# A change to a kernel

A Trainium2 kernel in raw Bass. Each change is traced through the code before it is run; then its result is given, and at the end why.

## The inputs

From the reference program:

~~~python
kernel_name = 'mk_gnn_ffn_d1_gnn_r64_161b16'
~~~

The reference program's inputs, by name, type and shape:

~~~text
x: float32 [10000, 512]
src: int32 [2500]
dst: int32 [2500]
L0_gnn_Wq: float32 [512, 512]
L0_gnn_Wk: float32 [512, 512]
L0_gnn_Wv: float32 [512, 512]
L0_gnn_Wo: float32 [512, 512]
L0_gnn_ln1_g: float32 [512]
L0_gnn_ln1_b: float32 [512]
L0_gnn_ln2_g: float32 [512]
L0_gnn_ln2_b: float32 [512]
L0_gnn_W1: float32 [512, 32]
L0_gnn_b1: float32 [32]
L0_gnn_W2: float32 [32, 512]
L0_gnn_b2: float32 [512]
L0_ffn_w_up: float32 [32, 512]
L0_ffn_w_down: float32 [512, 32]
~~~

## The kernel

This version passes the check below. Parts that the changes do not touch are left out, as marked.

~~~python
import concourse.bass as bass
from concourse import mybir
from contextlib import ExitStack
def gnn_ffn_kernel(nc, x, src, dst, Wq, Wk, Wv, Wo, ln1_g, ln1_b, ln2_g, ln2_b, W1, b1, W2, b2, w_up, w_down, out):
    F32, F32R, BF16, I32 = mybir.dt.float32, mybir.dt.float32r, mybir.dt.bfloat16, mybir.dt.int32
    ALU, ACT, AX = mybir.AluOpType, mybir.ActivationFunctionType, mybir.AxisListType
    P = 128
    N, D = x.shape
    E = src.shape[0]
    H, FF = 8, W1.shape[1]
    KC = D // P
    ROWS = 2 * P
    NODE_UNITS = -(-N // ROWS)
    LAST_BASE = N - ROWS
    EDGE_UNITS = -(-E // ROWS)
    ETILES = 2 * EDGE_UNITS
    EPAD = EDGE_UNITS * ROWS
    UNITS = NODE_UNITS + EDGE_UNITS
    EPS = 1e-5
    MAGIC = 1.5 * 2.0 ** 23
    NEG = -3.0e38
    SKIP = 1 << 20
    MSTEP0 = 4
    MLEN = 3
    M_ITERS = EDGE_UNITS
    NSTEP0 = MSTEP0 + MLEN * (M_ITERS + 1)
    SET_G = 11
    LO = 32
    HP = LO + H
    F_ITERS = (EDGE_UNITS - 2) // 2
# ... lines 31 to 33 left out
    sb = lambda shape, dt=F32: es.enter_context(nc.sbuf_tensor(f"sb{next(serial)}", shape, dt))
    ps = lambda: es.enter_context(nc.psum_tensor(f"bank{next(serial)}", [P, 512], F32))
    sem = lambda name: es.enter_context(nc.semaphore(name))
    two = lambda shape, dt=F32: [sb(shape, dt), sb(shape, dt)]
    with es:
# ... lines 39 to 41 left out
        w1_sb, w1g, wd_raw = sb([P, KC, FF]), sb([P, KC, 3, FF]), sb([P, KC, FF])
        g1_bc, g2_bc, bln2_bc = sb([P, D]), sb([P, D]), sb([P, D])
        g1_col, bln1_col, b1_col, c1_col = sb([P, KC]), sb([P, KC]), sb([3 * FF, 1]), sb([3 * FF, 1])
        w2e = sb([3 * FF + 2, D], F32R)
# ... lines 46 to 52 left out
        headsel, headexp = sb([P, KC, HP]), sb([HP, KC, P], F32R)
        xin, xb, x1, res = (two([P, 2, D]) for _ in range(4))
        xn, xg1, s, sg, um, qm = (sb([P, 2, D]) for _ in range(6))
        junk = sb([P, 4, D], BF16)
        w2f, wu_raw, wu_t, w2lo = qm[0:3 * FF + 1, 0, :], qm[0:FF, 1, :], sg[0:FF, 0, :], sg[:, 1, :]
        brow = um[3 * FF:3 * FF + 1, 0, :]
        hexp = [x1[j][0:HP, 0, :].rearrange("h (k c) -> h k c", k=KC) for j in range(2)]
        xT, xqT = sb([P, KC, ROWS]), sb([P, KC, ROWS], BF16)
        hTe = two([3 * FF + 2, ROWS], F32R)
        hfull = sb([2 * FF, ROWS])
        q2, q2T = sb([P, 2, FF], BF16), sb([2 * FF, P], BF16)
        st, mv, tR, R, Rm = two([P, 2, 6]), two([P, 2, 2]), sb([P, 2]), two([P, 2]), two([P, 2])
        mvn = sb([P, 2])
        ssum, mneg, ss2, t2, r2 = two([P, 2]), two([P, 2]), two([P, 2]), sb([P, 2]), two([P, 2])
        xsum, m3neg, ss3, t3, r3 = two([P, 2]), two([P, 2]), two([P, 2]), sb([P, 2]), two([P, 2])
        am, amr, ainv, K, rs1 = sb([P, 2]), sb([P, 2]), sb([P, 2]), two([P, 2]), two([P, 2])
        h1, h2, h3 = (sb([P, 2, FF]) for _ in range(3))
        hmx, hmc, hinv, rs2 = sb([P, 2]), sb([P, 2]), sb([P, 2]), two([P, 2])
        eg = sb([P, 4, D])
        est, emv, etr, er, erm = sb([P, 4, 6]), sb([P, 4, 2]), sb([P, 4]), sb([P, 4]), sb([P, 4])
        emn = sb([P, 4])
        fr = sb([P, ETILES])
        hT = sb([P, 2, KC, ROWS])
        kq, prod, vS, wv = two([P, 2, ROWS]), sb([P, KC, ROWS]), sb([P, KC, ROWS]), two([P, ROWS])
        aT = sb([P, KC, EPAD + 1])
        dstrow_i = aT[0:HP, 0, :].bitcast(I32)
        mx, zz, dd, wc, rz = (sb([HP, ROWS + 1]), sb([HP, ROWS + 1]), sb([HP, 2, ROWS]), sb([HP, 2, ROWS]),
                              sb([HP, ROWS]))
        abf = dd
        ab = sb([HP, 2, ROWS], F32R)
        xg = [eg[:, 0:2, :], eg[:, 2:4, :]]
        y = hT[:, 0].rearrange("p k r -> p (k r)").rearrange("p (j d) -> p j d", j=2)
        aC = [hT[:, 1], wq_sb[:, :, 0:ROWS]]
        res_e = [t[:].rearrange("p k r -> p (k r)").rearrange("p (j d) -> p j d", j=2) for t in (prod, vS)]
        eidx, gidx, sidx = sb([P, 4], I32), two([P, 2], I32), two([P, 2], I32)
        TP, FB, SMQ, SMZ, EB = [ps(), ps()], [ps(), ps()], ps(), ps(), [ps(), ps()]
        wo_in, w_in, l_in, qkv_in, blo_in, set_v, set_g, set_pe, set_a = (sem(n) for n in ("wo_in", "w_in", "l_in", "qkv_in", "blo_in", "set_v", "set_g", "set_pe", "set_a"))
        xload = [sem("xload0"), sem("xload1")]
        odone = [sem("odone0"), sem("odone1")]
        sdone = [sem("sdone0"), sem("sdone1")]
        A_bn, A_mv, R_t, R_s = sem("A_bn"), sem("A_mv"), sem("R_t"), sem("R_s")
        xn_s, xg1_s, xb_s, hlo_s, lists_s = (sem(n) for n in ("xn_s", "xg1_s", "xb_s", "hlo_s", "lists_s"))
        xt_pe, xT_s, z_s, hT_s, f_s = (sem(n) for n in ("xt_pe", "xT_s", "z_s", "hT_s", "f_s"))
        s_s, mneg_s, sq2_s, t2_s, r2_s, sg_s = (sem(n) for n in (
            "s_s", "mneg_s", "sq2_s", "t2_s", "r2_s", "sg_s"))
        x1_s, m3neg_s, um_s, sq3_s, t3_s, r3_s = (sem(n) for n in (
            "x1_s", "m3neg_s", "um_s", "sq3_s", "t3_s", "r3_s"))
        F_c, K_s = sem("F_c"), sem("K_s")
        qm_s, xq_pe, xqT_s, up_s = sem("qm_s"), sem("xq_pe"), sem("xqT_s"), sem("up_s")
        G_c, G_d, q2_s, q2_pe, q2T_s, dn_s, res_s = (sem(n) for n in (
            "G_c", "G_d", "q2_s", "q2_pe", "q2T_s", "dn_s", "res_s"))
        egl, eb_s, emv_s, etr_s, er_s, eh_s = (sem(n) for n in ("egl", "eb_s", "emv_s", "etr_s", "er_s", "eh_s"))
        et_pe, hTe_s, qk_pe, kq_s, prod_s, e_pe = (sem(n) for n in ("et_pe", "eT_s", "qk_pe", "kq_s", "prod_s", "e_pe"))
        sm_c, dd_s, wc_s, abh_s, ab_s, v_pe, vS_s, bc_pe, wv_s, sc_s = (sem(n) for n in (
            "sm_c", "dd_s", "wc_s", "abh_s", "ab_s", "v_pe", "vS_s", "bc_pe", "wv_s", "sc_s"))
        xgl = [sem("xgl0"), sem("xgl1")]
        y_s, aC_s, o_pe = sem("y_s"), [sem("aC0_s"), sem("aC1_s")], sem("o_pe")
        eidx_s, gidx_s, sidx_s = sem("eidx_s"), sem("gidx_s"), sem("sidx_s")
        block = es.enter_context(nc.Block())
        def bc_rows(t, n):
            return t[:].unsqueeze(1).broadcast_to([P, n, D])
        def bc_last(t, n):
            return t[:].unsqueeze(2).broadcast_to([P, 2, n])
        def back(q, par, k):
            n = par - k
            return q + n // 2, n % 2
        def num(q, par):
            return 2 * q + par
        def at_least(eng, sm, value):
            if not (isinstance(value, int) and value <= 0):
                eng.wait_ge(sm, value)
        def m_step(h, r, t):
            c = MLEN * r + t
            return MSTEP0 // 2 + MLEN * h + c // 2, c % 2
        def live_at(step):
            return lambda k: 0 <= step - k < UNITS
        always = lambda k: True
        nothing = lambda: None
        @block.sync
        def _(sp):
# ... lines 133 to 135 left out
            def load(q, par, base):
                u = num(q, par)
                at_least(sp, xn_s, 2 * (u - 1))
                at_least(sp, xb_s, u - 1)
                sp.dma_start(xin[par][:], x[base, :].rearrange("(j p) d -> p j d", p=P)).then_inc(xload[par], 16)
            def store(q, par, lo):
                sp.wait_ge(res_s, 2 * num(q, par) + 2)
                for j in range(2):
                    sp.dma_start(out[lo(j), :], res[par][:, j, :]).then_inc(odone[par], 16)
# ... lines 145 to 147 left out
            load(0, 1, rows(0, 1))
            for t, v in ((w1_sb, mat(W1)), (g1_bc, ln1_g.partition_broadcast(P)), (g2_bc, ln2_g.partition_broadcast(P)),
                         (bln2_bc, ln2_b.partition_broadcast(P)), (g1_col, col(ln1_g)), (bln1_col, col(ln1_b)),
                         (wd_raw, mat(w_down)), (wu_raw, w_up)):
# ... lines 152 to 173 left out
            for step in range(MSTEP0):
                q, par = divmod(step + 2, 2)
                load(q, par, rows(q, par))
                if step >= 3:
                    q, par = divmod(step - 3, 2)
                    store(q, par, orow(q, par))
            with sp.Fori(MSTEP0 // 2, NODE_UNITS // 2 - 2) as i:
# ... lines 181 to 189 left out
            def load_aT(k):
                if k > 1:
                    sp.wait_ge(o_pe, 2 * (k - 1))
                sp.dma_start(aC[k % 2], aT[:, :, k * ROWS + 1:(k + 1) * ROWS + 1]).then_inc(aC_s[k % 2], 16)
# ... lines 194 to 197 left out
            for u in range(NODE_UNITS - 6, NODE_UNITS):
                q, par = divmod(u, 2)
                if u > NODE_UNITS - 6:
                    load_aT(u - (NODE_UNITS - 7))
# ... lines 202 to 209 left out
        def _(dve):
            V = nc.vector
            def edge_lists():
                dve.wait_ge(l_in, 16 * 7)
                V.tensor_tensor(sbias[:], dstrow_i[:, 1:EPAD + 1], dstrow_i[:, 0:EPAD], ALU.not_equal)
                V.tensor_tensor(notlast[:], nxt_i[:], dst_i[:], ALU.is_equal)
                V.tensor_scalar(gdst_i[:], dst_i[:], 0, None, ALU.max).then_inc(lists_s, 1)
                dve.wait_ge(lists_s, 1)
                V.memset(sbias[:, 0:1], 1.0)
                V.memset(aT[:, :, 0:1], 0.0).then_inc(sc_s, 4)
                V.tensor_scalar(notlast[:], notlast[:], float(SKIP), None, ALU.mult).then_inc(lists_s, 1)
                dve.wait_ge(lists_s, 2)
                V.tensor_scalar(sbias[:], sbias[:], NEG, None, ALU.mult)
                V.tensor_tensor(sct_i[:], notlast[:], gdst_i[:], ALU.add).then_inc(lists_s, 1)
            def stage_A(q, par):
                dve.wait_ge(xload[par], 16 * q + 16)
                for j in range(2):
                    V.bn_stats(st[par][:, j, :], xin[par][:, j, :]).then_inc(A_bn, 1)
            def aggregate(q, par):
                u = num(q, par)
                for j in range(2):
                    dve.wait_ge(A_bn, 2 * u + 1 + j)
                    dve.nop(nofuse=True)
                    V.bn_aggr(mv[par][:, j, :], st[par][:, j, :]).then_inc(A_mv, 1)
            def stage_A_edge(q, par, k):
                u = num(q, par)
                dve.wait_ge(xgl[par], 32 * (q - NODE_UNITS // 2) + 32)
                if not isinstance(k, int) or k > 0:
                    dve.wait_ge(xn_s, 2 * u)
                for j in range(2):
                    dve.wait_ge(o_pe, 2 * k + 1 + j)
                    V.scalar_tensor_tensor(y[:, j, :], xg[par][:, j, :], fr[:, bass.ds(2 * k + j, 1)], EB[j][:],
                                           ALU.mult, ALU.add).then_inc(y_s, 1)
                for j in range(2):
                    dve.wait_ge(y_s, 2 * k + 1 + j)
                    V.bn_stats(st[par][:, j, :], y[:, j, :]).then_inc(A_bn, 1)
            def stage_C(q, par, j):
                u = num(q, par)
                if j == 0:
                    dve.wait_ge(xg1_s, u + 1)
                    at_least(dve, sq2_s, 2 * u)
                dve.wait_ge(f_s, 2 * u + 1 + j)
                V.scalar_tensor_tensor(s[:, j, :], FB[j][:], 1.0, xg1[:, j, :], ALU.mult, ALU.add,
                                       accum_out=ssum[par][:, j:j + 1]).then_inc(s_s, 1)
            def s_mean(q, par):
                u = num(q, par)
                dve.wait_ge(s_s, 2 * u + 2)
                V.tensor_scalar(mneg[par][:], ssum[par][:], -1.0 / D, None, ALU.mult).then_inc(mneg_s, 1)
            def stage_D(q, par, j):
                u = num(q, par)
                if j == 0:
                    dve.wait_ge(mneg_s, u + 1)
                    at_least(dve, x1_s, 2 * u)
                V.scalar_tensor_tensor(sg[:, j, :], s[:, j, :], mneg[par][:, j:j + 1], g2_bc[:], ALU.add,
                                       ALU.mult).then_inc(sg_s, 1)
            def stage_E(q, par):
                u = num(q, par)
                dve.wait_ge(sg_s, 2 * u + 2)
                dve.wait_ge(r2_s, u + 1)
                dve.wait_ge(xb_s, u + 1)
                at_least(dve, res_s, 2 * (u - 1))
                for j in range(2):
                    V.scalar_tensor_tensor(x1[par][:, j, :], sg[:, j, :], r2[par][:, j:j + 1], xb[par][:, j, :],
                                           ALU.mult, ALU.add, accum_out=xsum[par][:, j:j + 1]).then_inc(x1_s, 1)
            def x1_mean(q, par):
                u = num(q, par)
                dve.wait_ge(x1_s, 2 * u + 2)
                V.tensor_scalar(m3neg[par][:], xsum[par][:], -1.0 / D, None, ALU.mult).then_inc(m3neg_s, 1)
            def stage_F1(q, par):
                u = num(q, par)
                dve.wait_ge(um_s, 2 * u + 2)
                V.tensor_reduce(am[:], um[:], AX.X, ALU.max, apply_absolute_value=True).then_inc(F_c, 1)
            def stage_F2(q, par, n):
                u = num(q, par)
                dve.wait_ge(F_c, 4 * u + n)
                if n == 1:
                    dve.wait_ge(r3_s, u + 1)
                    V.tensor_tensor(amr[:], am[:], r3[par][:], ALU.mult).then_inc(F_c, 1)
                elif n == 2:
                    V.tensor_scalar(amr[:], amr[:], EPS, None, ALU.max).then_inc(F_c, 1)
# ... lines 290 to 292 left out
                else:
                    V.scalar_tensor_tensor(K[par][:], ainv[:], 127.0, r3[par][:], ALU.mult, ALU.mult).then_inc(K_s, 1)
            def stage_G(q, par, n):
                u = num(q, par)
# ... lines 297 to 316 left out
                else:
                    dve.wait_ge(G_d, u + 1)
                    at_least(dve, q2_pe, u)
                    V.tensor_scalar(q2[:], h1[:], MAGIC, MAGIC, ALU.add, ALU.subtract).then_inc(q2_s, 1)
            def stage_H(q, par, edge):
                u = num(q, par)
                if edge:
                    at_least(dve, sidx_s, u - NODE_UNITS)
                else:
                    at_least(dve, odone[par], 32 * q)
                dest = (res_e if edge else res)[par]
                for j in range(2):
                    dve.wait_ge(dn_s, 2 * u + 1 + j)
                    V.scalar_tensor_tensor(dest[:, j, :], FB[j][:], rs2[par][:, j:j + 1], x1[par][:, j, :],
                                           ALU.mult, ALU.add).then_inc(res_s, 1)
            def hidden_low(q, par):
                u = num(q, par)
                dve.wait_ge(hT_s, 2 * u + 2)
                V.tensor_tensor(hTe[par][FF:2 * FF, :], hfull[FF:, :], hTe[par][FF:2 * FF, :].bitcast(F32),
                                ALU.subtract).then_inc(hlo_s, 1)
            def step(q, par, live=always, k=None, edge_result=False, gaps={}):
                gap = lambda name: gaps.get(name, nothing)()
                unit = lambda n: back(q, par, n)
                run = lambda n, stage, *a: stage(*unit(n), *a) if live(n) else None
                if k is None:
                    run(0, stage_A)
                    gap("stats")
                    run(4, stage_H, edge_result)
                    run(0, aggregate)
                else:
                    run(0, stage_A_edge, k)
                    run(0, aggregate)
                    run(4, stage_H, edge_result)
                gap("A")
                run(2, stage_E)
                run(1, hidden_low)
                run(2, x1_mean)
                gap("E")
                for n in (1, 2, 3):
                    run(3, stage_G, n)
                run(1, stage_C, 0)
                run(3, stage_G, 4)
                run(1, stage_C, 1)
                run(3, stage_G, 5)
                run(1, s_mean)
                run(3, stage_G, 6)
                gap("G6")
                run(3, stage_G, 7)
                gap("G7")
                run(3, stage_G, 8)
                run(2, stage_F1)
                gap("F1")
                run(1, stage_D, 0)
                run(2, stage_F2, 1)
                run(1, stage_D, 1)
                for n in (2, 3, 4):
                    run(2, stage_F2, n)
            def edge_stats(i):
                dve.wait_ge(egl, 64 * i + 64)
                for j in range(4):
                    V.bn_stats(est[:, j, :], eg[:, j, :]).then_inc(eb_s, 1)
                for j in range(4):
                    dve.wait_ge(eb_s, 4 * i + 1 + j)
                    dve.nop(nofuse=True)
                    V.bn_aggr(emv[:, j, :], est[:, j, :]).then_inc(emv_s, 1)
            def edge_exponents(i):
                c = 5 * i
                sbw = sbias[:, bass.ds(i * ROWS, ROWS)]
                e = SMZ[0:HP, 0:ROWS]
                dve.wait_ge(e_pe, i + 1)
                at_least(dve, ab_s, i)
                V.tensor_tensor_scan(mx[:, 1:], sbw, e, mx[:, 0:1], ALU.add, ALU.max).then_inc(sm_c, 1)
                dve.wait_ge(sm_c, c + 1)
                V.tensor_tensor(dd[:, 0, :], e, mx[:, 1:], ALU.subtract).then_inc(dd_s, 1)
                V.tensor_tensor(dd[:, 1, :], mx[:, 0:ROWS], mx[:, 1:], ALU.subtract).then_inc(sm_c, 1)
                dve.wait_ge(sm_c, c + 2)
                V.tensor_tensor(dd[:, 1, :], dd[:, 1, :], sbw, ALU.min).then_inc(dd_s, 1)
                V.tensor_copy(mx[:, 0:1], mx[:, ROWS:ROWS + 1])
            def edge_weights(i):
                c = 5 * i
                dve.wait_ge(wc_s, i + 1)
                V.tensor_tensor_scan(zz[:, 1:], wc[:, 1, :], wc[:, 0, :], zz[:, 0:1], ALU.mult,
                                     ALU.add).then_inc(sm_c, 1)
                dve.wait_ge(sm_c, c + 3)
                V.reciprocal(rz[:], zz[:, 1:])
                V.tensor_tensor(wc[:, 1, :], wc[:, 1, :], zz[:, 0:ROWS], ALU.mult).then_inc(sm_c, 1)
                dve.wait_ge(sm_c, c + 4)
                V.tensor_copy(zz[:, 0:1], zz[:, ROWS:ROWS + 1])
                V.tensor_tensor(abf[:], wc[:], rz[:].unsqueeze(1).broadcast_to([HP, 2, ROWS]),
                                ALU.mult).then_inc(sm_c, 1)
            def edge_low(i):
                dve.wait_ge(abh_s, i + 1)
                V.tensor_tensor(ab[LO:, :, :], abf[LO:, :, :], ab[LO:, :, :].bitcast(F32),
                                ALU.subtract).then_inc(ab_s, 1)
            def edge_weigh(i, m):
                dve.wait_ge(vS_s, 2 * i + 1 + m // 2)
                dve.wait_ge(bc_pe, 4 * i + 1 + m)
                V.tensor_tensor(wv[m % 2][:], EB[m % 2][:, 0:ROWS], vS[:, m, :], ALU.mult).then_inc(wv_s, 1)
            def edge_scan(i, m):
                dve.wait_ge(wv_s, 4 * i + 1 + m)
                V.tensor_tensor_scan(aT[:, m, bass.ds(i * ROWS + 1, ROWS)], EB[m % 2][:, ROWS:2 * ROWS], wv[m % 2][:],
                                     aT[:, m, bass.ds(i * ROWS, 1)], ALU.mult, ALU.add).then_inc(sc_s, 1)
# ... lines 419 to 470 left out
            for t in range(1, MSTEP0):
                step(*divmod(t, 2), live_at(t), gaps={"A": edge_lists if t == 1 else nothing})
            def m_body(h, r, first=False, last=False):
                i = 2 * h + r
                now = lambda f, *a: nothing if last else lambda: f(i, *a)
                before = lambda f, *a: nothing if first else lambda: f(i - 1, *a)
                seq = lambda *fs: lambda: [f() for f in fs]
                step(*m_step(h, r, 0), gaps={"E": now(edge_stats), "F1": before(edge_exponents)})
                step(*m_step(h, r, 1), gaps={"E": before(edge_weights), "F1": before(edge_low)})
                step(*m_step(h, r, 2), gaps={"stats": before(edge_weigh, 0), "A": before(edge_scan, 0),
                                             "E": seq(before(edge_weigh, 1), before(edge_weigh, 2),
                                                      before(edge_scan, 1), before(edge_scan, 2)),
                                             "G6": before(edge_weigh, 3), "G7": before(edge_scan, 3)})
            m_body(0, 0, first=True)
            m_body(0, 1)
# ... lines 486 to 489 left out
            for t in range(NSTEP0, NODE_UNITS):
                step(*divmod(t, 2))
            for t in range(NODE_UNITS, NODE_UNITS + 4):
                step(*divmod(t, 2), k=t - NODE_UNITS)
            with dve.Fori(2, F_ITERS) as i:
                for par in range(2):
                    step(NODE_UNITS // 2 + i, par, k=2 * i + par, edge_result=True)
            for t in range(UNITS - 2, UNITS + 4):
                step(*divmod(t, 2), live_at(t), k=t - NODE_UNITS, edge_result=True)
        @block.scalar
        def _(act):
            A = nc.scalar
            def normalise(q, par, edge):
                u = num(q, par)
                act.wait_ge(R_s, u + 1)
                at_least(act, xg1_s, u)
                at_least(act, xt_pe, 2 * u)
                rows = y if edge else xin[par]
                for j in range(2):
                    A.activation(xn[:, j, :], rows[:, j, :], ACT.Identity, bias=Rm[par][:, j:j + 1],
                                 scale=R[par][:, j:j + 1]).then_inc(xn_s, 1)
            def quantise(q, par):
                u = num(q, par)
                act.wait_ge(K_s, u + 1)
                at_least(act, xq_pe, 2 * u)
                for j in range(2):
                    A.activation(qm[:, j, :], um[:, j, :], ACT.Identity, bias=posmagic[:],
                                 scale=K[par][:, j:j + 1]).then_inc(qm_s, 1)
            def evict_xqT(q, par):
                u = num(q, par)
                at_least(act, up_s, u)
                for b in range(2):
                    act.wait_ge(xq_pe, 2 * u + 1 + b)
                    A.activation(xqT[:, 2 * b:2 * b + 2, :].rearrange("p k r -> p (k r)"), TP[b][:], ACT.Identity,
                                 bias=negmagic[:]).then_inc(xqT_s, 1)
            def square_s(q, par):
                u = num(q, par)
                act.wait_ge(mneg_s, u + 1)
                for j in range(2):
                    A.activation(junk[:, j, :], s[:, j, :], ACT.Square, bias=mneg[par][:, j:j + 1],
                                 accum_out=ss2[par][:, j:j + 1]).then_inc(sq2_s, 1)
            def centre_x1(q, par):
                u = num(q, par)
                act.wait_ge(m3neg_s, u + 1)
                for j in range(2):
                    A.activation(um[:, j, :], x1[par][:, j, :], ACT.Identity,
                                 bias=m3neg[par][:, j:j + 1]).then_inc(um_s, 1)
            def square_x1(q, par):
                act.wait_ge(m3neg_s, num(q, par) + 1)
                for j in range(2):
                    A.activation(junk[:, 2 + j, :], x1[par][:, j, :], ACT.Square, bias=m3neg[par][:, j:j + 1],
                                 accum_out=ss3[par][:, j:j + 1]).then_inc(sq3_s, 1)
            def evict_xT(q, par):
                u = num(q, par)
                at_least(act, z_s, u)
                for b in range(2):
                    act.wait_ge(xt_pe, 2 * u + 1 + b)
                    A.activation(xT[:, 2 * b:2 * b + 2, :].rearrange("p k r -> p (k r)"), TP[b][:],
                                 ACT.Copy).then_inc(xT_s, 1)
            def evict_q2T(q, par):
                act.wait_ge(q2_pe, num(q, par) + 1)
                at_least(act, dn_s, 2 * num(q, par))
                A.activation(q2T[:], SMQ[0:2 * FF, 64:64 + P // 2].bitcast(BF16), ACT.Copy).then_inc(q2T_s, 1)
            def relu(q, par):
                u = num(q, par)
                act.wait_ge(z_s, u + 1)
                at_least(act, f_s, 2 * (u - 1))
                at_least(act, hlo_s, u)
                A.activation(hTe[par][0:3 * FF, :], SMZ[0:3 * FF, 0:ROWS], ACT.Relu, bias=c1_col[:]).then_inc(hT_s, 1)
                A.activation(hfull[FF:, :], SMZ[FF:2 * FF, 0:ROWS], ACT.Relu, bias=c1_col[FF:2 * FF]).then_inc(hT_s, 1)
            def step(q, par, live=always, edge=False, gaps={}):
                gap = lambda name: gaps.get(name, nothing)()
                run = lambda n, stage, *a: stage(*back(q, par, n), *a) if live(n) else None
                gap("start")
                run(1, relu)
                gap("relu")
                run(3, evict_xqT)
                run(0, normalise, edge)
                gap("xn")
                run(2, square_x1)
                gap("sq3")
                run(2, centre_x1)
                gap("um")
                run(0, evict_xT)
                gap("xT")
                run(3, evict_q2T)
                gap("q2T")
                run(1, square_s)
                gap("sq2")
                run(2, quantise)
                gap("qm")
            def edge_norm(i):
                act.wait_ge(er_s, i + 1)
                for j in range(4):
                    A.activation(eg[:, j, :], eg[:, j, :], ACT.Identity, bias=erm[:, j:j + 1],
                                 scale=er[:, j:j + 1]).then_inc(eh_s, 1)
            def edge_hT(i, r):
                act.wait_ge(et_pe, 4 * i + 1 + r)
                A.activation(hT[:, r // 2, 2 * (r % 2):2 * (r % 2) + 2, :].rearrange("p k r -> p (k r)"),
                             EB[r % 2][:], ACT.Copy).then_inc(hTe_s, 1)
            def edge_kq(i, m):
                act.wait_ge(qk_pe, 4 * i + 1 + m)
                at_least(act, prod_s, 4 * i - 1 + m)
                A.activation(kq[m % 2][:].rearrange("p s r -> p (s r)"), EB[m % 2][:], ACT.Copy).then_inc(kq_s, 1)
            def edge_v(i, r):
                act.wait_ge(v_pe, 2 * i + 1 + r)
                A.activation(vS[:, 2 * r:2 * r + 2, :].rearrange("p k r -> p (k r)"), EB[r][:],
                             ACT.Copy).then_inc(vS_s, 1)
            def edge_exp(i):
                act.wait_ge(dd_s, 2 * i + 2)
                A.activation(wc[:].rearrange("p s r -> p (s r)"), dd[:].rearrange("p s r -> p (s r)"), ACT.Exp,
                             scale=float(D // H) ** -0.5).then_inc(wc_s, 1)
            def edge_high(i):
                act.wait_ge(sm_c, 5 * i + 5)
                at_least(act, bc_pe, 4 * i)
                A.activation(ab[:].rearrange("p s r -> p (s r)"), abf[:].rearrange("p s r -> p (s r)"),
                             ACT.Copy).then_inc(abh_s, 1)
            def weights():
                act.wait_ge(set_pe, 2)
                A.activation(wupT[:].rearrange("p k f -> p (k f)"), TP[0][:, 0:KC * FF // 2].bitcast(BF16), ACT.Copy)
                A.activation(wdT[:], TP[1][0:2 * FF, 0:D // 2].bitcast(BF16), ACT.Copy).then_inc(set_a, 1)
            for t in range(MSTEP0):
                step(*divmod(t, 2), live_at(t), gaps={"xn": weights if t == 0 else nothing})
            def m_body(h, r, first=False, last=False):
                i = 2 * h + r
                now = lambda f, *a: nothing if last else lambda: f(i, *a)
                before = lambda f, *a: nothing if first else lambda: f(i - 1, *a)
                seq = lambda *fs: lambda: [f() for f in fs]
                step(*m_step(h, r, 0), gaps={"start": before(edge_kq, 3), "um": before(edge_v, 0), "xT": now(edge_norm),
                                             "sq2": before(edge_v, 1), "qm": before(edge_exp)})
                step(*m_step(h, r, 1), gaps={"relu": seq(now(edge_hT, 0), now(edge_hT, 1)),
                                             "xn": seq(now(edge_hT, 2), now(edge_hT, 3)), "sq3": before(edge_high),
                                             "q2T": now(edge_kq, 0), "qm": now(edge_kq, 1)})
                step(*m_step(h, r, 2), gaps={"xT": now(edge_kq, 2)})
            m_body(0, 0, first=True)
            m_body(0, 1)
            with act.Fori(1, M_ITERS // 2) as h:
                m_body(h, 0)
                m_body(h, 1)
            m_body(M_ITERS // 2, 0, last=True)
            for t in range(NSTEP0, NODE_UNITS):
                step(*divmod(t, 2))
            with act.Fori(NODE_UNITS // 2, UNITS // 2) as i:
                for par in range(2):
                    step(i, par, edge=True)
            for t in range(UNITS, UNITS + 3):
                step(*divmod(t, 2), live_at(t))
        @block.gpsimd
        def _(pool):
            G = nc.gpsimd
            G.memset(ident[:], 0.0)
            G.memset(headsel[:], 0.0)
            for t in hexp:
                G.memset(t, 1.0)
            G.memset(posmagic[:], MAGIC).then_inc(set_g, 1)
            done = iter(range(1, SET_G))
            def select(t, compare_op, fill, base, pattern, channel_multiplier):
                pool.wait_ge(set_g, next(done))
                G.affine_select(out=t, in_=t, compare_op=compare_op, fill=fill, base=base, pattern=pattern,
                                channel_multiplier=channel_multiplier).then_inc(set_g, 1)
            select(ident[:], ALU.not_equal, 1.0, 0, [[-1, P]], 1)
            half = P // 2
            for r in range(2):
                for c in (0, LO):
                    select(headsel[r * half:(r + 1) * half, :, c:c + H], ALU.not_equal, 1.0, -r, [[-2, KC], [1, H]], 0)
            for c, t in enumerate(hexp):
                select(t, ALU.is_ge, 0.0, half * c * LO, [[P, KC], [1, P]], -half)
                select(t, ALU.is_ge, 0.0, half - 1 - half * c * LO, [[-P, KC], [-1, P]], half)
            pool.wait_ge(set_g, next(done))
            G.tensor_copy(ident_bf[:], ident[:]).then_inc(set_g, 1)
            def rows_scale(q, par, node):
                u = num(q, par)
                pool.wait_ge(A_mv, 2 * u + 2)
                pool.nop(nofuse=True)
                if node:
                    G.tensor_scalar(tR[:], mv[par][:, :, 1], 1.0 + EPS, EPS * EPS, ALU.mult, ALU.add).then_inc(R_t, 1)
                else:
                    G.tensor_scalar(tR[:], mv[par][:, :, 1], 1.0, EPS, ALU.mult, ALU.add).then_inc(R_t, 1)
                G.tensor_scalar(mvn[:], mv[par][:, :, 0], -1.0, 0.0, ALU.mult, ALU.add)
                pool.wait_ge(R_t, 2 * u + 1)
                G.tensor_tensor(R[par][:], tR[:], neghalf[:, 0:2], ALU.pow).then_inc(R_t, 1)
                pool.wait_ge(R_t, 2 * u + 2)
                G.tensor_tensor(Rm[par][:], mvn[:], R[par][:], ALU.mult).then_inc(R_s, 1)
            def add_b(q, par, rows):
                u = num(q, par)
                at_least(pool, x1_s, 2 * (u - 1))
                G.tensor_tensor(xb[par][:], rows[par][:], bc_rows(bln2_bc, 2), ALU.add).then_inc(xb_s, 1)
            def s_scale(q, par):
                u = num(q, par)
                pool.wait_ge(sq2_s, 2 * u + 2)
                pool.nop(nofuse=True)
                G.tensor_scalar(t2[:], ss2[par][:], 1.0 / D, EPS, ALU.mult, ALU.add).then_inc(t2_s, 1)
                pool.wait_ge(t2_s, u + 1)
                G.tensor_tensor(r2[par][:], t2[:], neghalf[:, 0:2], ALU.pow).then_inc(r2_s, 1)
            def gain1(q, par):
                u = num(q, par)
                pool.wait_ge(xn_s, 2 * u + 2)
                at_least(pool, s_s, 2 * u)
                G.tensor_tensor(xg1[:], xn[:], bc_rows(g1_bc, 2), ALU.mult).then_inc(xg1_s, 1)
            def x1_scale(q, par):
                u = num(q, par)
                pool.wait_ge(sq3_s, 2 * u + 2)
                pool.nop(nofuse=True)
                G.tensor_scalar(t3[:], ss3[par][:], 1.0 / D, EPS, ALU.mult, ALU.add).then_inc(t3_s, 1)
                pool.wait_ge(t3_s, u + 1)
                G.tensor_tensor(r3[par][:], t3[:], neghalf[:, 0:2], ALU.pow).then_inc(r3_s, 1)
            def step(q, par, live=always, k=None, gaps={}):
                gap = lambda name: gaps.get(name, nothing)()
                run = lambda n, stage, *a: stage(*back(q, par, n), *a) if live(n) else None
                gap("start")
                run(1, gain1)
                run(2, s_scale)
                run(0, rows_scale, k is None)
                gap("R")
                run(1, add_b, xin if k is None or k == 0 else xg)
                gap("b")
                run(2, x1_scale)
                gap("r3")
            def gather_edges(i):
                at_least(pool, et_pe, 4 * i)
                G.tensor_copy(eidx[:, 0:2], src_i[:, bass.ds(2 * i, 2)])
                G.tensor_copy(eidx[:, 2:4], gdst_i[:, bass.ds(2 * i, 2)]).then_inc(eidx_s, 1)
                pool.wait_ge(eidx_s, i + 1)
                pool.nop(nofuse=True)
                for t in range(4):
                    G.indirect_dma_start(eg[:, t, :], None, x[:, :],
                                         bass.IndirectOffsetOnAxis(ap=eidx[:, t:t + 1], axis=0)).then_inc(egl, 16)
            def edge_scale(i):
                pool.wait_ge(emv_s, 4 * i + 4)
                pool.nop(nofuse=True)
                G.tensor_scalar(emn[:], emv[:, :, 0], -1.0, 0.0, ALU.mult, ALU.add)
                G.tensor_scalar(etr[:], emv[:, :, 1], 1.0, EPS, ALU.mult, ALU.add).then_inc(etr_s, 1)
                pool.wait_ge(etr_s, 2 * i + 1)
                G.tensor_tensor(er[:], etr[:], neghalf[:], ALU.pow).then_inc(etr_s, 1)
                pool.wait_ge(etr_s, 2 * i + 2)
                G.tensor_copy(fr[:, bass.ds(2 * i, 2)], er[:, 2:4])
                G.tensor_tensor(erm[:], emn[:], er[:], ALU.mult).then_inc(er_s, 1)
            def edge_prod(i, m):
                pool.wait_ge(kq_s, 4 * i + 1 + m)
                at_least(pool, e_pe, i)
                G.tensor_tensor(prod[:, m, :], kq[m % 2][:, 0, :], kq[m % 2][:, 1, :], ALU.mult).then_inc(prod_s, 1)
            def gather_dst(par, k):
                G.tensor_copy(gidx[par][:], gdst_i[:, bass.ds(2 * k, 2)]).then_inc(gidx_s, 1)
                pool.wait_ge(gidx_s, k + 1)
                pool.nop(nofuse=True)
                for j in range(2):
                    G.indirect_dma_start(xg[par][:, j, :], None, x[:, :],
                                         bass.IndirectOffsetOnAxis(ap=gidx[par][:, j:j + 1], axis=0)
                                         ).then_inc(xgl[par], 16)
            def scatter(h, par):
                k = 2 * h + par
                pool.wait_ge(res_s, 2 * (NODE_UNITS + k) + 2)
                at_least(pool, sdone[1 - par], 32 * (h + par))
                G.tensor_copy(sidx[par][:], sct_i[:, bass.ds(2 * k, 2)]).then_inc(sidx_s, 1)
                pool.wait_ge(sidx_s, k + 1)
                pool.nop(nofuse=True)
                for j in range(2):
                    G.indirect_dma_start(out[:, :], bass.IndirectOffsetOnAxis(ap=sidx[par][:, j:j + 1], axis=0),
                                         res_e[par][:, j, :], None, bounds_check=N - 1,
                                         oob_is_err=False).then_inc(sdone[par], 16)
            pool.wait_ge(set_v, 4)
            step(0, 0, live_at(0))
            pool.wait_ge(set_v, 16)
            for t in range(1, MSTEP0):
                step(*divmod(t, 2), live_at(t))
            pool.wait_ge(lists_s, 3)
            gather_edges(0)
            def m_body(h, r, first=False, last=False, more=True):
                i = 2 * h + r
                now = lambda f, *a: nothing if last else lambda: f(i, *a)
                before = lambda f, *a: nothing if first else lambda: f(i - 1, *a)
                seq = lambda *fs: lambda: [f() for f in fs]
                step(*m_step(h, r, 0), gaps={"R": before(edge_prod, 2), "b": before(edge_prod, 3)})
                step(*m_step(h, r, 1), gaps={"start": now(edge_scale), "r3": now(edge_prod, 0)})
                step(*m_step(h, r, 2), gaps={"r3": seq((lambda: gather_edges(i + 1)) if more else nothing,
                                                       now(edge_prod, 1))})
            m_body(0, 0, first=True)
            m_body(0, 1)
            with pool.Fori(1, M_ITERS // 2 - 1) as h:
                m_body(h, 0)
                m_body(h, 1)
            m_body(M_ITERS // 2 - 1, 0)
            m_body(M_ITERS // 2 - 1, 1, more=False)
            m_body(M_ITERS // 2, 0, last=True, more=False)
            pool.wait_ge(et_pe, 4 * M_ITERS)
            gather_dst(0, 0)
            gather_dst(1, 1)
            for t in range(NSTEP0, NODE_UNITS):
                step(*divmod(t, 2))
            NH = NODE_UNITS // 2
            for k in range(EDGE_UNITS + 4):
                h, par = divmod(k, 2)
                def write():
                    if k == 4:
                        pool.wait_ge(odone[0], 32 * (NODE_UNITS // 2))
                        pool.wait_ge(odone[1], 32 * (NODE_UNITS // 2))
                    if k >= 4:
                        scatter(h - 2, par)
                def gather():
                    if 1 <= k < EDGE_UNITS - 1:
                        pool.wait_ge(xb_s, NODE_UNITS + k)
                        gather_dst(1 - par, k + 1)
                step(NH + h, par, live_at(NODE_UNITS + k), k=k, gaps={"b": gather, "r3": write})
            for par in range(2):
                pool.wait_ge(sdone[par], 32 * (EDGE_UNITS // 2))
        @block.tensor
        def _(pe):
            T = nc.tensor
# ... lines 798 to 814 left out
            def transpose_rows(rows, count):
                for b in range(2):
                    yield b
                    for kk in range(2):
                        k = 2 * b + kk
                        for j in range(2):
                            last = T.transpose(TP[b][:, kk * ROWS + j * P:kk * ROWS + (j + 1) * P],
                                               rows[:, j, k * P:(k + 1) * P], ident[:])
                    last.then_inc(count, 1)
            def transpose_xq(q, par):
                u = num(q, par)
                pe.wait_ge(qm_s, 2 * u + 2)
                for b in transpose_rows(qm, xq_pe):
                    pe.wait_ge(xT_s, 2 * min_unit(u + 2) + 1 + b)
            def up(q, par):
                u = num(q, par)
                pe.wait_ge(xqT_s, 2 * u + 2)
                at_least(pe, q2T_s, u)
                for j in range(2):
                    for k in range(KC):
                        last = T.matmul(SMQ[:, j * FF:(j + 1) * FF], xqT[:, k, j * P:(j + 1) * P], wupT[:, k, :],
                                        start=(k == 0), stop=(k == KC - 1))
                last.then_inc(up_s, 1)
            def transpose_x(q, par, quant):
                u = num(q, par)
                pe.wait_ge(xn_s, 2 * u + 2)
                for b in transpose_rows(xn, xt_pe):
                    if quant:
                        pe.wait_ge(xqT_s, 2 * (u - 3) + 1 + b)
                    else:
                        at_least(pe, xT_s, 2 * (u - 1) + 1 + b)
            def transpose_q2(q, par):
                u = num(q, par)
                pe.wait_ge(q2_s, u + 1)
                pe.nop(nofuse=True)
                T.transpose(SMQ[0:2 * FF, 64:64 + P // 2].bitcast(BF16), q2[:].rearrange("p j f -> p (j f)"),
                            ident_bf[:]).then_inc(q2_pe, 1)
            def hidden(q, par, scores):
                u = num(q, par)
                pe.wait_ge(xT_s, 2 * u + 2)
                at_least(pe, hT_s, 2 * u)
                if scores is not None:
                    pe.wait_ge(sm_c, 5 * scores + 2)
                for k in range(KC):
                    last = T.matmul(SMZ[0:3 * FF, 0:ROWS], w1g[:, k, :, :].rearrange("p c f -> p (c f)"), xT[:, k, :],
                                    start=(k == 0), stop=(k == KC - 1))
                last.then_inc(z_s, 1)
            def down(q, par):
                u = num(q, par)
                pe.wait_ge(q2T_s, u + 1)
                pe.wait_ge(s_s, 2 * min_unit(u + 2) + 2)
                for j in range(2):
                    T.matmul(FB[j][:], q2T[j * FF:(j + 1) * FF, :], wdT[j * FF:(j + 1) * FF, :], start=True,
                             stop=True).then_inc(dn_s, 1)
            def ffn(q, par, after_down):
                u = num(q, par)
                pe.wait_ge(hlo_s, u + 1)
                for j in range(2):
                    if after_down:
                        pe.wait_ge(res_s, 2 * (u - 3) + 1 + j)
                    else:
                        at_least(pe, s_s, 2 * (u - 1) + 1 + j)
                    T.matmul(FB[j][:], hTe[par][:, j * P:(j + 1) * P], w2e[:], start=True, stop=True).then_inc(f_s, 1)
            def min_unit(u):
                return min(u, UNITS - 1) if isinstance(u, int) else u
            def step(q, par, live=always, scores=None, gaps={}):
                gap = lambda name: gaps.get(name, nothing)()
                run = lambda n, stage, *a: stage(*back(q, par, n), *a) if live(n) else None
                run(1, hidden, scores)
                gap("z")
                run(3, transpose_xq)
                gap("xqT")
                run(3, up)
                gap("up")
                run(1, ffn, live(4))
                gap("f")
                run(0, transpose_x, live(3))
                gap("xT")
                run(3, transpose_q2)
                gap("q2T")
                run(3, down)
                gap("down")
            def edge_transpose(i, r):
                side, b = divmod(r, 2)
                pe.wait_ge(eh_s, 4 * i + (2 if side == 0 else 4))
                if r < 2:
# ... lines 901 to 909 left out
            def edge_qk(i, m, first):
                if m == 0:
                    pe.wait_ge(hTe_s, 4 * i + 4)
                elif m >= 2 and first:
                    pe.wait_ge(kq_s, 4 * i - 1 + m)
                elif m >= 2:
                    pe.wait_ge(sc_s, 4 * i + 1 + m)
                for side, w in ((0, wk_sb), (1, wq_sb)):
                    for k in range(KC):
                        last = T.matmul(EB[m % 2][:, side * ROWS:(side + 1) * ROWS], w[:, k, m * P:(m + 1) * P],
                                        hT[:, side, k, :], start=(k == 0), stop=(k == KC - 1))
                last.then_inc(qk_pe, 1)
            def edge_scores(g, q, par):
                pe.wait_ge(prod_s, 4 * g + 4)
                pe.wait_ge(hT_s, 2 * num(q, par))
                for m in range(KC):
                    last = T.matmul(SMZ[0:HP, 0:ROWS], headsel[:, m, :], prod[:, m, :], start=(m == 0), stop=(m == KC - 1))
                last.then_inc(e_pe, 1)
            def edge_v(g, r):
                pe.wait_ge(kq_s, 4 * g + 3 + r)
                for mm in range(2):
                    m = 2 * r + mm
                    for k in range(KC):
                        last = T.matmul(EB[r][:, mm * ROWS:(mm + 1) * ROWS], wv_sb[:, k, m * P:(m + 1) * P],
                                        hT[:, 0, k, :], start=(k == 0), stop=(k == KC - 1))
                last.then_inc(v_pe, 1)
            def edge_broadcast(g, m, last):
                if m == 0:
                    pe.wait_ge(ab_s, g + 1)
                if m < 2 and last:
                    pe.wait_ge(vS_s, 2 * g + 1 + m)
                elif m < 2:
                    pe.wait_ge(kq_s, 4 * g + 5 + m)
                else:
                    pe.wait_ge(sc_s, 4 * g + 3 + m)
                T.matmul(EB[m % 2][:], headexp[:, m, :], ab[:].rearrange("h s r -> h (s r)"), start=True,
                         stop=True).then_inc(bc_pe, 1)
            def edge_output(h, par, j):
                k = num(h, par)
                if j == 0:
                    pe.wait_ge(aC_s[par], 16 * h + 16)
                at_least(pe, y_s, 2 * (k - 1) + 1 + j)
                for c in range(KC):
                    last = T.matmul(EB[j][:], aC[par][:, c, j * P:(j + 1) * P], wo_sb[:, c, :], start=(c == 0),
                                    stop=(c == KC - 1))
                last.then_inc(o_pe, 1)
            def output_gaps(h, par):
                return {"xqT": lambda: edge_output(h, par, 0), "xT": lambda: edge_output(h, par, 1)}
            for t in range(MSTEP0):
                step(*divmod(t, 2), live_at(t), gaps={"up": (lambda: pe.wait_ge(blo_in, 16)) if t == 1 else nothing})
            def m_body(h, r, first=False, last=False):
                i = 2 * h + r
                now = lambda f, *a: nothing if last else lambda: f(i, *a)
                before = lambda f, *a: nothing if first else lambda: f(i - 1, *a)
                seq = lambda *fs: lambda: [f() for f in fs]
                step(*m_step(h, r, 0), gaps={"xqT": before(edge_v, 0), "xT": before(edge_scores, *m_step(h, r, 0)),
                                             "q2T": before(edge_v, 1)})
                step(*m_step(h, r, 1), scores=None if first else i - 1, gaps={
                    "z": seq(now(edge_transpose, 0), now(edge_transpose, 1)),
                    "xqT": seq(now(edge_transpose, 2), now(edge_transpose, 3)),
                    "xT": now(edge_qk, 0, first), "q2T": now(edge_qk, 1, first),
                    "down": before(edge_broadcast, 0, last)})
                step(*m_step(h, r, 2), gaps={
                    "xqT": before(edge_broadcast, 1, last), "up": before(edge_broadcast, 2, last),
                    "f": before(edge_broadcast, 3, last), "xT": now(edge_qk, 2, first), "q2T": now(edge_qk, 3, first)})
            m_body(0, 0, first=True)
            m_body(0, 1)
# ... lines 977 to 980 left out
            for t in range(NSTEP0, NODE_UNITS - 1):
                step(*divmod(t, 2))
            NH = NODE_UNITS // 2
            step(NH - 1, 1, gaps=dict(output_gaps(0, 0), z=lambda: pe.wait_ge(wo_in, 16)))
            with pe.Fori(0, F_ITERS) as i:
                for par in range(2):
                    step(NH + i, par, gaps=output_gaps(i + par, 1 - par))
            step(NH + F_ITERS, 0, gaps=output_gaps(F_ITERS, 1))
            for t in range(UNITS - 1, UNITS + 3):
                step(*divmod(t, 2), live_at(t))
_INS = ['x', 'src', 'dst', 'L0_gnn_Wq', 'L0_gnn_Wk', 'L0_gnn_Wv', 'L0_gnn_Wo', 'L0_gnn_ln1_g', 'L0_gnn_ln1_b',
        'L0_gnn_ln2_g', 'L0_gnn_ln2_b', 'L0_gnn_W1', 'L0_gnn_b1', 'L0_gnn_W2', 'L0_gnn_b2', 'L0_ffn_w_up',
        'L0_ffn_w_down']
def kernel(**inputs):
# ... lines 995 to 1000 left out
    for name in _INS:
        a = _np.ascontiguousarray(inputs[name])
        arrays[f"in_{name}_dram"] = a
        args.append(nc.dram_tensor(f"in_{name}_dram", a.shape, _mybir.dt.from_np(a.dtype), kind="ExternalInput").ap())
    args.append(nc.dram_tensor("out_dram", inputs['x'].shape, _mybir.dt.from_np(_np.dtype('float32')),
# ... lines 1006 to 1010 left out
~~~

## The check

Each version is built for the chip and then run in the instruction-level simulator with its race detector on. The run must end, and the outputs must be finite and agree with the reference within bounds. A version can fail by a data race, a semaphore race, a deadlock, NaN or inf, wrong values, a read of memory that it has not written, or a refusal by the build. The simulator fills memory that was never written with NaN and refuses most reads of bytes that still belong to an earlier tile.

## Change 1, to the kernel above

~~~diff
--- before.py
+++ after.py
@@ -95,6 +95,7 @@
         xt_pe, xT_s, z_s, hT_s, f_s = (sem(n) for n in ("xt_pe", "xT_s", "z_s", "hT_s", "f_s"))
         s_s, mneg_s, sq2_s, t2_s, r2_s, sg_s = (sem(n) for n in (
             "s_s", "mneg_s", "sq2_s", "t2_s", "r2_s", "sg_s"))
+        sgc_s = sem("sgc_s")
         x1_s, m3neg_s, um_s, sq3_s, t3_s, r3_s = (sem(n) for n in (
             "x1_s", "m3neg_s", "um_s", "sq3_s", "t3_s", "r3_s"))
         F_c, K_s = sem("F_c"), sem("K_s")
@@ -248,6 +249,7 @@
                 if j == 0:
                     dve.wait_ge(xg1_s, u + 1)
                     at_least(dve, sq2_s, 2 * u)
+                    at_least(dve, sg_s, 2 * u)
                 dve.wait_ge(f_s, 2 * u + 1 + j)
                 V.scalar_tensor_tensor(s[:, j, :], FB[j][:], 1.0, xg1[:, j, :], ALU.mult, ALU.add,
                                        accum_out=ssum[par][:, j:j + 1]).then_inc(s_s, 1)
@@ -368,7 +370,8 @@
                 gap("F1")
                 run(1, stage_D, 0)
                 run(2, stage_F2, 1)
-                run(1, stage_D, 1)
+                if k is not None:
+                    run(1, stage_D, 1)
                 for n in (2, 3, 4):
                     run(2, stage_F2, n)
             def edge_stats(i):
@@ -534,6 +537,11 @@
                 for j in range(2):
                     A.activation(um[:, j, :], x1[par][:, j, :], ACT.Identity,
                                  bias=m3neg[par][:, j:j + 1]).then_inc(um_s, 1)
+            def centre_s(q, par):
+                u = num(q, par)
+                act.wait_ge(mneg_s, u + 1)
+                at_least(act, x1_s, 2 * u)
+                A.activation(sg[:, 1, :], s[:, 1, :], ACT.Identity, bias=mneg[par][:, 1:2]).then_inc(sgc_s, 1)
             def square_x1(q, par):
                 act.wait_ge(m3neg_s, num(q, par) + 1)
                 for j in range(2):
@@ -574,6 +582,8 @@
                 gap("xT")
                 run(3, evict_q2T)
                 gap("q2T")
+                if not edge:
+                    run(1, centre_s)
                 run(1, square_s)
                 gap("sq2")
                 run(2, quantise)
@@ -686,6 +696,9 @@
                 pool.wait_ge(xn_s, 2 * u + 2)
                 at_least(pool, s_s, 2 * u)
                 G.tensor_tensor(xg1[:], xn[:], bc_rows(g1_bc, 2), ALU.mult).then_inc(xg1_s, 1)
+            def gain2(q, par):
+                pool.wait_ge(sgc_s, num(q, par) + 1)
+                G.tensor_tensor(sg[:, 1, :], sg[:, 1, :], g2_bc[:], ALU.mult).then_inc(sg_s, 1)
             def x1_scale(q, par):
                 u = num(q, par)
                 pool.wait_ge(sq3_s, 2 * u + 2)
@@ -704,6 +717,8 @@
                 run(1, add_b, xin if k is None or k == 0 else xg)
                 gap("b")
                 run(2, x1_scale)
+                if k is None:
+                    run(1, gain2)
                 gap("r3")
             def gather_edges(i):
                 at_least(pool, et_pe, 4 * i)
~~~

### Trace

1. The hunks, in order.
- New semaphore `sgc_s`.
- `stage_C` gains `at_least(dve, sg_s, 2 * u)` at j == 0.
- The DVE `step` runs `stage_D(.., 1)` only when `k is not None`. It touches `sg[:, 1, :]` and `sg_s`.
- ACT gains `centre_s`, which reads `s[:, 1, :]` and `mneg[par]`, writes `sg[:, 1, :]` and increments `sgc_s`.
- The ACT `step` calls it under `if not edge`, before `square_s`.
- Pool gains `gain2`, which rewrites `sg[:, 1, :]` times `g2_bc` and increments `sg_s`.
- The Pool `step` calls it when `k is None`.

2. Semaphore creation. `sgc_s` is a plain counter, starts at 0, and is raised by ACT only. Its one waiter is `gain2` at u + 1. For unit 0 the value is 1, met by `centre_s(0)` alone. The printed semaphores stay below the 256 on the core, of which some are reserved.

3. Can two engines' increments on `sg_s` satisfy a wait falsely? In a node step, unit u gets one from `stage_D(u, 0)` and one from `gain2(u)`. `stage_E(u)` runs in step u+2 and waits for 2u + 2. On DVE, `stage_D(u+1, 0)` comes after it, so DVE has given at most u+1. Could Pool already have given u+2? `gain2(u+1)` needs `sgc_s` at u+2, hence `mneg_s` at u+2, which `s_mean(u+1)` raises later in DVE step u+2, after `stage_E(u)`. So 2u + 2 means u+1 from each engine. For u = 0: value 2, one each. The count is exact.

4. The added `stage_C` wait. In step u+1, `stage_E(u-1)` has already waited for `sg_s` at 2(u-1)+2 = 2u. At u = 0 the wait is skipped; at u = 1 it is 2, already waited for. It cannot block. It also places the rewrite of `s[:, 1, :]` behind `gain2(u-1)`, hence behind `centre_s(u-1)`, which waited on nothing that `stage_C(u)` produces.

5. Node-phase access to `sg[:, 1, :]`. `centre_s(u)` waits for `mneg_s` at u+1, after both `s_s` increments, so `s` and `mneg` are written. It also waits for `x1_s` at 2u, the completion of both instructions of `stage_E(u-1)`, the previous readers. `gain2` follows through `sgc_s`, and `stage_E(u)` follows through `sg_s`. The order is closed.

6. Operands. ACT takes SBUF input, an SBUF [P, 1] bias and SBUF output; Pool takes [P, D] SBUF operands with no PSUM. `gain2` reads `g2_bc`, filled before the setup point; Pool passes `set_v` 16 before step 1, and also sits behind DVE work through `sgc_s`. The exact `set_v` increments are left out. `w2lo` aliases `sg[:, 1, :]`; PE waits for `blo_in` at 16 before `ffn(0)`, and `f_s`, `s_s`, `mneg_s` follow before `centre_s(0)`. The DMA lines behind `blo_in` are left out.

7. Is there a deadlock in the node phase? In step t Pool's `gain2(t-1)` waits for ACT `centre_s(t-1)`. ACT needs only that step's `R_s`, given by `rows_scale(t)` earlier in Pool's step, plus PE and DVE work of the step. DVE reaches `s_mean` before the r3-dependent `stage_F2`, and Pool's `x1_scale` comes before `gain2`.
In the merged phase, step m_step 0 has `edge_prod` 2 and 3 in gaps "R" and "b", before `gain2`. In step 1, `edge_prod(i, 0)` follows `gain2`, while ACT's `edge_kq(i, 0)` precedes `centre_s`. In step 2, `edge_prod(i, 1)` and the next gather also follow; nothing ACT waits for in that step before `centre_s` needs them. No cycle appears.

8. The switch at step NODE_UNITS. Unit NODE_UNITS-1 is handled by DVE with k = 0, so `stage_D(.., 1)` runs on DVE. ACT runs with `edge=True`, so `centre_s` is skipped. Pool has k = 0, so `gain2` is skipped. The three engines agree, and DVE has waited in `stage_E(NODE_UNITS-2)` for the previous `gain2`. This holds through the ACT `Fori(NODE_UNITS // 2, UNITS // 2)`, the last step being UNITS-1.

9. Do the three engines also agree in the tail? ACT's last loop is `for t in range(UNITS, UNITS + 3): step(*divmod(t, 2), live_at(t))`. It passes no `edge`, so the default `edge=False` holds. At t = UNITS, `live_at(UNITS)(1)` tests 0 <= UNITS-1 < UNITS, which is true. Therefore `centre_s(UNITS-1)` is issued. The old loop could omit the argument because `normalise`, its only user, is not live there.
On DVE, `for t in range(UNITS - 2, UNITS + 4)` passes `k=t - NODE_UNITS`, so at t = UNITS `stage_D(UNITS-1, 1)` also writes `sg[:, 1, :]`. Pool passes k for all k in `range(EDGE_UNITS + 4)`, so `gain2` does not run.

10. Does anything order these two writes? `centre_s(UNITS-1)` waits for `mneg_s` at UNITS and `x1_s` at 2(UNITS-1). Neither includes `stage_D(UNITS-1, 1)`: `mneg_s` comes from `s_mean` earlier in that DVE step, and `x1_s` from `stage_E(UNITS-2)` earlier still.
In the other direction, DVE between `s_mean` and `stage_D(.., 1)` waits for `G_c`/`G_d`-type steps of unit UNITS-3 (partly left out in stage_G), `um_s` for UNITS-2 and `r3_s` for UNITS-2. ACT raises `um_s` in `centre_x1` and `sq3_s` in `square_x1`, both before `centre_s` in its queue. `sgc_s` is waited for by nobody here. DVE meets ACT's later work only in `stage_E(UNITS-1)`, through `r2_s` and thus `sq2_s`, after `stage_D`. So two engines write the same `sg[:, 1, :]` bytes unordered.

11. Consequence for values. If ACT writes last, row half 1 lacks the `g2_bc` factor; if DVE writes last, the value is right. `sg_s` still reaches 2·UNITS through both `stage_D` calls, so the run need not hang. The value error depends on timing and on how far g2 is from 1; the missing order does not.

12. Weighing. Counts, operands and waits in the node phase close. The fault is in the drain step t = UNITS, where ACT falls back to `edge=False` while DVE and Pool are in edge mode. The write-write conflict on `sg[:, 1, :]` exists on every schedule; wrong values are only possible. The forecast is a data race reported between ACT's `centre_s` and DVE's `stage_D`.

Verdict before the run: it fails with a data race (chance of passing: 4 in 100).

### Result

The version deadlocked.

~~~text
DeadlockException: Deadlock detected!
simulate(): machine quiescent with 12 timeline(s) still parked — deadlock:
  Core 0: ACT waits for PL, PL waits for ACT.
  The program has branches, so an instruction said to be still to come may never run.
  Core 0: ACT is stuck at I-3288 (Activation, kernel.py:594): er_s (Sem159) is 0 and must be >= 1. PL I-4612 (TensorTensor, kernel.py:741) would add 1, but comes 6 instructions after I-4603, where PL is stuck; 5 more instructions would add to it.
  Core 0: PL is stuck at I-4603 (TensorTensor, kernel.py:701): sgc_s (Sem135) is 3 and must be >= 4. ACT I-3297 (Activation, kernel.py:544) would add 1, but comes 7 instructions after I-3288, where ACT is stuck; 18 more instructions would add to it.
  Core 0: PE is stuck at I-6190 (EventSemaphore, just before kernel.py:882): q2T_s (Sem152) is 1 and must be >= 2. ACT I-3294 (Activation,
~~~

## Trying a fix

ACT is stuck in `edge_norm(0)`: `er_s` is 0, needing 1. Pool is stuck in `gain2(3)`: `sgc_s` is 3, needing 4. Both are in step MSTEP0 = 4. ACT runs `edge_norm` in gap "xT", ahead of the new `centre_s`. Pool raises `er_s` in `edge_scale`, in the next step's "start" gap, behind the new `gain2`. Each waits for the other; trace step 7 overlooked this. PE's `q2T_s` shortage follows from ACT (its line is cut). A repair must issue `centre_s` before gap "xT": `s_mean` needs nothing from that gap or `evict_q2T`. Delaying `gain2` past `edge_scale` would put it in Pool's next step. Trace steps 9 and 10 also stand: ACT's tail omits `edge=True`, so `centre_s(UNITS-1)` races `stage_D`.

~~~diff
--- before.py
+++ after.py
@@ -580,9 +580,9 @@
                 gap("um")
                 run(0, evict_xT)
+                if not edge:
+                    run(1, centre_s)
                 gap("xT")
                 run(3, evict_q2T)
                 gap("q2T")
-                if not edge:
-                    run(1, centre_s)
                 run(1, square_s)
                 gap("sq2")
@@ -644,5 +644,5 @@
                     step(i, par, edge=True)
             for t in range(UNITS, UNITS + 3):
-                step(*divmod(t, 2), live_at(t))
+                step(*divmod(t, 2), live_at(t), edge=True)
         @block.gpsimd
         def _(pool):
~~~

`centre_s(3)` now precedes `edge_norm(0)`, so `gain2(3)` can finish and Pool reaches `edge_scale(0)`. Before `s_mean`, DVE and PE need only ACT work that stays ahead of `centre_s` or belongs to earlier steps. In the tail `normalise` is not live, so `edge=True` only drops the stray write. The counts on `sg_s` and `sgc_s` stay exact. The remaining risk lies in left-out setup and merged-loop lines; a pass is likely. Chance of passing: 88 in 100.

The patched version passed the check.

The pass confirms that the cycle is gone; the patched version was not run on a chip. It cures the fault and keeps the whole change, but `edge_norm` and `edge_kq(i, 2)` now wait on ACT behind that step's `s_mean`. No run tested the tail's `edge=True` alone. "A repair must issue `centre_s` before gap "xT"" is too strong: reordering either queue so that the cycle breaks would do.

## Why change 1 failed

The rule comes from the code and the message: each queue issues in order, so two waits can never be met when each one's next producer sits behind the other. Before the change, Pool's last wait on ACT in m_step 0 was `sq3_s`, which ACT raises before gap "xT". The same cycle would hang a chip (not run).

The trace in hindsight. Step 7 went wrong. It said that "ACT needs only that step's `R_s`" from Pool. That leaves out `xg1_s` from `gain1`, which is harmless because `gain1` comes before `gain2` in Pool's step, and it leaves out `er_s` in m_step 0. For that step it listed only Pool's `edge_prod` calls. Setting ACT's `"xT": now(edge_norm)` beside Pool's `"start": now(edge_scale)` in the next step would have shown the cycle.

Step 12's "waits in the node phase close" and its forecast of a reported race fall with it, as does step 11's remark that the run need not hang.

Steps 9 and 10 describe a second fault in the tail that follows from the printed lines, unless a left-out wait in `stage_G` orders the two writes. The failing run stopped long before it, so no run showed it. The patched version passes `edge=True` there and does not have it.

To carry over. When a wait on another engine is added to a pipelined step, list every wait ahead of its producer on that engine, gap callbacks included. Check that none can be met only, directly or through other engines, by what the waiting engine issues after the new wait.
